# A change to a kernel

A Trainium2 kernel in raw Bass. Each change is traced through the code before it is run; then its result is given, and at the end why.

## The inputs

From the reference program:

~~~python
kernel_name = 'mk_macaron_d1_jaxref_r8_05fe4f'
~~~

The reference program's inputs, by name, type and shape:

~~~text
L0_attn_x: float32 [8, 512, 128]
L0_attn_Wq: float32 [128, 128]
L0_attn_Wk: float32 [128, 64]
L0_attn_Wv: float32 [128, 64]
L0_attn_Wo: float32 [128, 128]
L0_attn_head_scales: float32 [8]
L0_attn_head_dirs: float32 [8, 3]
L0_ffn_gate_w: float32 [16, 128]
L0_ffn_w1: float32 [16, 128, 512]
L0_ffn_w2: float32 [16, 512, 128]
~~~

## The kernel

This version passes the check below. Parts that the changes do not touch are left out, as marked.

~~~python
from contextlib import ExitStack
import numpy as np
import concourse.bass as bass
from concourse import mybir
F32 = mybir.dt.float32
BF16 = mybir.dt.bfloat16
I32 = mybir.dt.int32
ALU = mybir.AluOpType
ACT = mybir.ActivationFunctionType
X = mybir.AxisListType.X
P = 128
B, T, D = 8, 512, 128
TOKENS = B * T
TILES = TOKENS // P
TB = T // P
H, KV, HD = 8, 4, 16
G = H // KV
# ... lines 18 to 35 left out
def constants():
# ... lines 37 to 39 left out
    def add(name, a):
# ... lines 41 to 43 left out
    add("ident", np.eye(P))
# ... lines 45 to 48 left out
    add("cos", np.concatenate([cos, cos], -1))
    add("sin", np.concatenate([-sin, sin], -1))
    add("descend", np.broadcast_to(E - np.arange(E), (P, E)))
    add("base", np.broadcast_to(np.arange(E) * CAP - 1, (P, E)))
    add("token", np.arange(TB)[None, :] * P + p[:, None])
    add("nhalf", np.full((P, TB), -0.5))
# ... lines 55 to 57 left out
    add("own_head", np.broadcast_to(own_head, (P, G, KV, 2, HD)))
    add("repeat", (np.arange(H * SINKS)[None, :] % SINKS) == row)
# ... lines 60 to 63 left out
    addh("identb", np.eye(P))
# ... lines 65 to 87 left out
class Count:
# ... lines 89 to 95 left out
    def value(self):
        at = self.base + self.local
        return at if self.turn is None else self.turn * self.per + at
# ... lines 99 to 101 left out
class Bank:
    def __init__(self):
        self.last = None
    def take(self, eng, i, sem, reads, wait=lambda eng, s, value: eng.wait_ge(s, value)):
        if self.last is not None:
            s, value, at = self.last
            v = value(at if isinstance(at, int) == isinstance(i, int) else i - 1)
            if not isinstance(v, int) or v > 0:
                wait(eng, s, v)
        self.last = (sem, reads, i)
    def drain(self, eng, i):
        s, value, at = self.last
        eng.wait_ge(s, value(at if isinstance(at, int) else i - 1))
def macaron(nc, x, Wq, Wk, Wv, Wo, head_scales, head_dirs, gate_w, w1, w2, out):
# ... lines 116 to 131 left out
    with ctx:
        def sb(name, shape, dt=F32):
            return ctx.enter_context(nc.sbuf_tensor(name, shape, dt))
        def sem(name):
            return ctx.enter_context(nc.semaphore(name))
        cft = sb("cft", [P, cf.shape[1]])
        cht = sb("cht", [P, ch.shape[1]], BF16)
        tab = {k: cft[:, a:b] for k, (a, b) in at.items()}
        tab16 = {k: cht[:, a:b] for k, (a, b) in ath.items()}
        ident, identb = tab["ident"], tab16["identb"]
# ... lines 142 to 148 left out
        dirs = sb("dirs", [P, H, 3])
        hs4 = sb("hs4", [P, H])
# ... lines 151 to 193 left out
        roped = sb("roped", [P, TB, H + KV, HD])
        rtmp = sb("rtmp", [P, TB, H + KV, HD])
        dprod = sb("dprod", [P, TB, H, 3])
        dsum = sb("dsum", [P, TB, H])
        dscaled = sb("dscaled", [P, TB, H])
        part1 = sb("part1", [P, TB, H + KV, HD], BF16)
        part2 = sb("part2", [P, TB, H + KV, HD], BF16)
        rest = sb("rest", [P, TB, H + KV, HD])
# ... lines 202 to 218 left out
        on = sb("on", [P, D])
        oT = sb("oT", [P, P])
        sc = [ctx.enter_context(nc.psum_tensor(f"sc{i}", [P, 2, 512], F32)) for i in range(2)]
        b4, b5, b6, b7 = (ctx.enter_context(nc.psum_tensor(f"b{i}", [P, 512], F32)) for i in (4, 5, 6, 7))
        hid = [sc[0][:, 0, 0:CAP], sc[0][:, 1, 0:CAP], sc[1][:, 0, 0:CAP], sc[1][:, 1, 0:CAP]]
# ... lines 224 to 274 left out
        a_qkv_copied = sem("a_qkv_copied")
        a_roped = sem("a_roped")
        a_bent = sem("a_bent")
# ... lines 278 to 307 left out
        def wait(eng, s, value):
            if not isinstance(value, int) or value > 0:
                eng.wait_ge(s, value)
        def wait_apart(eng, s, value):
            if isinstance(value, int):
# ... lines 313 to 315 left out
            eng.wait_ge(s, value)
        def has(i, n):
            return not isinstance(i, int) or 0 <= i < n
        def sweep(eng, step, start, lo, hi, stop, counts=()):
            for i in range(start, lo):
                step(i)
            with eng.Fori(lo, hi) as i:
                for c, per in counts:
                    c.enter(i - lo, per)
                step(i)
            for c, per in counts:
                c.leave(hi - lo)
            for i in range(hi, stop):
                step(i)
        def sweep2(eng, step, start, lo, hi, stop, counts=()):
            for i in range(start, lo):
                step(i, i // 2, i % 2)
            with eng.Fori(lo // 2, hi // 2) as j:
                for c, per in counts:
                    c.enter(j - lo // 2, per)
                for u in range(2):
                    step(j * 2 + u, j, u)
            for c, per in counts:
                c.leave((hi - lo) // 2)
            for i in range(hi, stop):
                step(i, i // 2, i % 2)
        R_LO, R_HI = 2, B - 2
        E_LO, E_HI = 1, PAIRS - 1
        E2_LO, E2_HI = 2, PAIRS - 2
        def last_batch(b):
            return isinstance(b, int) and b == B
        def tiles(n, k):
            return xall[:, bass.ds(n, k), :]
        def rotate(v, link, u):
            half, h = HD // 2, H + KV
            two = slice(2 * u, 2 * u + 2)
            v.tensor_tensor(roped[:, two], qkv[:, two], cos4[:, two].unsqueeze(2).to_broadcast([P, 2, h, HD]), ALU.mult)
            v.tensor_tensor(rtmp[:, two, :, 0:half], qkv[:, two, :, half:], sin4[:, two, 0:half].unsqueeze(2).to_broadcast([P, 2, h, half]), ALU.mult)
            link(v.tensor_tensor(rtmp[:, two, :, half:], qkv[:, two, :, 0:half], sin4[:, two, half:].unsqueeze(2).to_broadcast([P, 2, h, half]), ALU.mult))
            v.tensor_tensor(roped[:, two], roped[:, two], rtmp[:, two], ALU.add).then_inc(a_roped, 1)
        block = ctx.enter_context(nc.Block())
        @block.sync
        def _(sp):
            sp.dma_start(xall[:, 0:TB, :], x_b[0]).then_inc(x_in[0], 16)
            sp.dma_start(cft[:, :], cf_d).then_inc(tables_in, 16)
            sp.dma_start(gw[:, :], gate_w).then_inc(tables_in, 16)
            sp.dma_start(cht[:, :], ch_d).then_inc(tables_in, 16)
            sp.dma_start(fresh[:], fresh_d).then_inc(fresh_in, 16)
            sp.dma_start(xall[:, TB:2 * TB, :], x_b[1]).then_inc(x_in[1], 16)
            for b in range(2, B):
                if b == 4:
                    sp.wait_ge(fresh_in, 16)
                    for a in range(PAIRS):
                        sp.dma_start(slots_p[0][a], fresh[:]).then_inc(fresh_out[0], 16)
                sp.wait_ge(x_in[b % 2], 16 * (b // 2))
                sp.dma_start(xall[:, TB * b:TB * (b + 1), :], x_b[b]).then_inc(x_in[b % 2], 16)
            for i in range(2):
                sp.dma_start(w1s[i][:, :], w1[i]).then_inc(w1_in[i], 16)
                sp.dma_start(w2s[i][:], w2_e[i]).then_inc(w2_in[i], 16)
            sp.dma_start(wqkv[:, 0:D], Wq).then_inc(weights_in, 16)
            sp.dma_start(wqkv[:, D:D + KV * HD], Wk).then_inc(weights_in, 16)
            sp.dma_start(wqkv[:, D + KV * HD:2 * D], Wv).then_inc(weights_in, 16)
            sp.dma_start(wo[:, :], Wo).then_inc(weights_in, 16)
            sp.dma_start(dirs[:].rearrange("p h c -> p (h c)"),
                         head_dirs.rearrange("h c -> (h c)").unsqueeze(0).to_broadcast([P, H * 3])).then_inc(weights_in, 16)
            sp.dma_start(hs4[:, :], head_scales.unsqueeze(0).to_broadcast([P, H])).then_inc(weights_in, 16)
            sp.dma_start(kT[KR:KR + MR].rearrange("r k t p -> r k (t p)"), ones_d).then_inc(weights_in, 16)
            def experts(phase):
                g0 = PAIRS * phase
                for s in range(2):
                    sp.wait_ge(scattered[s], 16 * TB * 4 * (1 + phase))
                sp.wait_ge(fresh_out[phase], 16 * PAIRS)
                sp.dma_start(rows[:, 0], slots_p[phase][0]).then_inc(rows_in, 16)
                if phase == 0:
                    sp.dma_start(x1_d, x_rows).then_inc(x_copied, 16)
                def step(p):
                    g = p + g0
                    first_pair, last_pair = isinstance(p, int) and p == 0, isinstance(p, int) and p == PAIRS - 1
                    if not last_pair:
                        sp.wait_ge(rows_in, (g + 1) * 16)
                        sp.dma_start(rows[:, bass.ds(p + 1, 1)], slots_p[phase][bass.ds(p + 1, 1)].rearrange("a p c w -> p a c w")).then_inc(rows_in, 16)
                    if not first_pair:
                        sp.wait_ge(e_yps[1], g)
                        sp.dma_start(w2s[1][:], w2_e[bass.ds(p * 2 + 1, 1)].rearrange("e p c d -> (e p) c d")).then_inc(w2_in[1], 16)
                    if last_pair and phase == 1:
                        return
                    nxt = 0 if last_pair else p * 2 + 2
                    sp.wait_ge(e_hid, (g * 2 + 1) * FC)
                    sp.dma_start(w1s[0][:, :], w1[bass.ds(nxt, 1)].rearrange("e p f -> (e p) f")).then_inc(w1_in[0], 16)
                    sp.wait_ge(e_hid, (g * 2 + 2) * FC)
                    sp.dma_start(w1s[1][:, :], w1[bass.ds(nxt + 1, 1)].rearrange("e p f -> (e p) f")).then_inc(w1_in[1], 16)
                    sp.wait_ge(e_yps[0], g + 1)
                    sp.dma_start(w2s[0][:], w2_e[bass.ds(nxt, 1)].rearrange("e p c d -> (e p) c d")).then_inc(w2_in[0], 16)
                sweep(sp, step, 0, E_LO, E_HI, PAIRS)
                if phase == 0:
                    sp.wait_ge(e_yps[1], PAIRS)
                    sp.dma_start(w2s[1][:], w2_e[1]).then_inc(w2_in[1], 16)
            experts(0)
            sp.wait_ge(x_copied, 16)
            for u in range(2):
                sp.wait_ge(e_scattered[u], 16 * PC * PAIRS // 2)
            for b in range(B):
                wait(sp, x1_in, 16 * b)
                sp.dma_start(xall[:, TB * b:TB * (b + 1), :], x1_b[b]).then_inc(x1_in, 16)
            for a in range(PAIRS):
                sp.dma_start(slots_p[1][a], fresh[:]).then_inc(fresh_out[1], 16)
            for b in range(B):
                sp.wait_ge(x_added, TB * (b + 1))
                sp.dma_start(out_b[b], xall[:, TB * b:TB * (b + 1), :]).then_inc(out_written, 16)
            experts(1)
            for u in range(2):
                sp.wait_ge(e_scattered[u], 16 * PC * PAIRS)
        @block.tensor
# ... lines 429 to 437 stand in the diff
            def r_turn(g, i, g_of):
                bank4.take(pe, i, r_xnT, lambda i: g_of(i) + 1)
                for t in range(TB):
                    pe.wait_ge(r_xn, g * TB + (t + 1))
                    last = turn(b4[:, P * t:P * (t + 1)], xn[:, t, :], ident)
                last.then_inc(r_turned, 1)
            def r_logit(g, i, g_of, bank, ps):
                pe.wait_ge(r_xnT, g + 1)
                bank.take(pe, i, r_diff, lambda i: g_of(i) + 1)
                for t in range(TB):
                    last = mm(ps[:, E * t:E * (t + 1)], xnT[:, t, :], gwT[:, :], start=(t == 0), stop=(t == TB - 1), skip_group_check=True)
                last.then_inc(r_logits, 1)
            def r_ranks(g, i, g_of):
                pe.wait_ge(r_onehot, g + 1)
                bank7.take(pe, i, r_based, lambda i: g_of(i) + 1)
                mm(b7[:, 0:TB * E], tab16["upto"], onehot[:].rearrange("p t e -> p (t e)"), start=True, stop=False, skip_group_check=True)
                for t in range(TB):
                    last = mm(b7[:, E * (t + 1):E * (TB + 1)].rearrange("p (t e) -> p t e", e=E), tab16["ones"],
                              onehot[:, t:t + 1, :].to_broadcast([P, TB - t, E]), start=False, stop=(t == TB - 1), skip_group_check=True)
                last.then_inc(r_rank, 1)
            def route_step(k, j, u):
                if has(k + 1, B):
                    r_turn(k + 1, k, lambda i: i + 1)
                if has(k, B):
                    r_ranks(k, k, lambda i: i)
                if has(k + 1, B):
                    r_logit(k + 1, k, lambda i: i + 1, bank5, b5)
            sweep2(pe, route_step, -1, R_LO, R_HI, B)
            def experts(phase):
                g0 = PAIRS * phase
                def turn_in(p):
                    g = p + g0
                    wait(pe, e_rows, (max(g - 2, g0) if isinstance(p, int) else g - 2) * PC)
                    for c in range(PC):
                        pe.wait_ge(e_xn, g * PC + (c + 1))
                        last = turn(b4[:, P * c:P * (c + 1)] if c < 4 else b5[:, 0:P], en[:, c, :], ident)
                    last.then_inc(e_turned, 1)
                def up(p, a):
# ... lines 476 to 479 left out
                    for f in range(FC):
                        wait(pe, e_gelu, (g * 2 + a - 1) * FC + f + 1)
                        mm(hid[f], w1s[a][:, P * f:P * (f + 1)], enT[:, :, HALF * a:HALF * (a + 1)],
                           start=True, stop=True).then_inc(e_hid, 1)
                def down(p, a):
# ... lines 485 to 487 left out
                    for f in range(FC):
                        pe.wait_ge(e_gelu, (g * 2 + a) * FC + f + 1)
                        last = mm(yps[a], w2s[a][:, f, :], hT[a][:, f, :], start=(f == 0), stop=(f == FC - 1))
                    last.then_inc(e_yps[a], 1)
                def turn_back(p):
# ... lines 493 to 499 left out
                    for c in range(PC):
                        last = turn(b4[:, P * c:P * (c + 1)] if c < 4 else b5[:, 0:P], yT[:, c, :], ident)
                    last.then_inc(e_back, 1)
                def step(p):
# ... lines 504 to 509 left out
                    if has(p + 1, PAIRS):
                        turn_in(p + 1)
                        if isinstance(p, int) and p == -1:
                            warm(3)
                    elif has(p, PAIRS):
# ... lines 515 to 517 left out
                    if has(p - 1, PAIRS) and not (isinstance(p, int) and p == PAIRS - 1):
                        turn_back(p - 1)
                pe.wait_ge(scattered[1], 16 * TB * 4 * (1 + phase))
                warm(8)
# ... lines 522 to 534 left out
            warm(8)
            def a_turn(bb, b):
                bank6.take(pe, b, a_xnT, lambda b: b + 4)
                for t in range(TB):
                    pe.wait_ge(a_xn, bb * TB + (t + 1))
                    last = turn(b6[:, P * t:P * (t + 1)], an[:, t, :], ident)
                last.then_inc(a_turned, 1)
            def a_project(bb, b, half):
                pe.wait_ge(a_xnT, bb + 1)
                bank6.take(pe, b, a_qkv_copied, lambda b: (b + 2) * 2 + half + 1)
                for u in range(2):
                    last = mm(b6[:, 2 * D * u:2 * D * (u + 1)], anT[:, 2 * half + u, :], wqkv[:, :],
                              start=(u == 0), stop=(u == 1), skip_group_check=True)
                last.then_inc(a_qkv, 1)
            def turn_q(n, t, bb, b, d):
                pe.wait_ge(a_stacked, bb * 2 + (t // 2 + 1))
                bank4.take(pe, b, q_copied, lambda b: b * TB + d + 1)
                for h in range(H):
                    last = turn(b4h[0:KR, P * h:P * (h + 1)], qs[:, t, h, :], identb)
                last.then_inc(q_turned, 1)
            def turn_k(n, t, b, d):
                bank4.take(pe, b, k_copied, lambda b: b * TB + d + 1)
                for j in range(KV):
                    last = turn(b4h[0:KR, P * j:P * (j + 1)], ks[:, t, j, :], identb)
                last.then_inc(k_turned, 1)
            def scores(n, t):
                pe.wait_ge(k_copied, n + 1)
                lo = 0 if t else P
                for h in range(2):
                    wait(pe, st_exp, n * 2 + h - 3)
                    for jj in range(2):
                        j = 2 * h + jj
                        bank = sc[h][:, jj, :].rearrange("p (g k) -> p g k", g=G)
                        for g in range(G):
                            last = mm(bank[:, g, lo:2 * P], qT[0:KR, j, g, t, :],
# ... lines 570 to 572 left out
            def sink_scores(t, b):
                bank7.take(pe, b, ps_diff, lambda b: b * ST + t)
                cols = b7[:, 0:H * SINKS].rearrange("p (h s) -> p h s", s=SINKS)
                if t == 1:
                    mm(cols, identb, tab16["sink1"].unsqueeze(1).to_broadcast([P, H, SINKS]), start=True, stop=False, skip_group_check=True)
                for h in range(H):
                    last = mm(cols[:, h, :], qT[0:KR, h // G, h % G, t, :], kT[0:KR, h // G, 0, 0:SINKS],
                              start=(t > 1 and h == 0), stop=(h == H - 1), skip_group_check=True)
                last.then_inc(sink_ready, 1)
            def turned_scores(n, t, h, more):
# ... lines 583 to 585 left out
                for jj in range(2):
                    j = 2 * h + jj
                    bank = sc[h][:, jj, :].rearrange("p (b g q) -> p b g q", b=2, g=G)
                    lo = 0 if t else 1
                    mm(bank[:, lo:], identb, tab16["turned_window"].rearrange("p (b q) -> p b q", b=2)[:, lo:].unsqueeze(2).to_broadcast([P, 2 - lo, G, P]),
                       start=True, stop=False, skip_group_check=True)
                    for kb in range(lo, 2):
                        last = mm(bank[:, kb], kT[:, j, t - 1 + kb, :], qT[:, j, :, t, :], start=False, stop=(kb == 1), skip_group_check=True)
                last.then_inc(st_ready, 1)
            def turn_max(n, b, d):
                pe.wait_ge(nm_split, n + 1)
                bank6.take(pe, b, nm_copied, lambda b: b * TB + d + 1)
                for g in range(G):
                    last = turn(b6h[KR:KR + MR, P * g:P * (g + 1)], nm3[:, g].rearrange("p k c -> p (k c)"), identb)
                last.then_inc(nm_turned, 1)
            def turn_sinks(t, bb, b):
                pe.wait_ge(ps_exp, bb * ST + t)
                bank6.take(pe, b, ps_copied, lambda b: b * ST + t if t < ST else b * ST)
                turn(b6[0:H * SINKS, 0:P], psk[t % 2][:, :], ident).then_inc(ps_turned, 1)
            def sink_values(b):
                bank7.take(pe, b, a_vsink, lambda b: b + 1, wait_apart)
                pe.wait_ge(v_copied, b * TB + 1)
                mm(b7[0:H * SINKS, 0:P], tab["repeat"][0:SINKS, :],
                   vaug[0:SINKS, 0].rearrange("p j c -> p (j c)"), start=True, stop=True).then_inc(a_vs, 1)
            def values(n, t, h, bb):
# ... lines 611 to 613 left out
                pe.wait_ge(st_exp, n * 2 + h + 1)
                first = 0 if t else 1
                for kb in range(first, 2):
                    for j in (2 * h, 2 * h + 1):
                        last = mm(b5[2 * HD * j:2 * HD * (j + 1), 0:G * P], vaug[:, t - 1 + kb, j, :],
                                  probs[t % 2][:, j, kb].rearrange("p g q -> p (g q)"),
                                  start=(kb == first), stop=(t == 0 and kb == 1), skip_group_check=True)
                if h == 1:
                    if t:
                        pe.wait_ge(ps_copied, bb * ST + t)
                        pe.wait_ge(a_vsink, bb + 1)
                        for g in range(G):
                            last = mm(b5[:, P * g:P * (g + 1)], vsink[:, g, :], pskT[:, :], start=False, stop=(g == G - 1), skip_group_check=True)
                    last.then_inc(pv_ready, 1)
            def turn_sums(n, b, d):
                pe.wait_ge(u_copied, n + 1)
                bank6.take(pe, b, o_normed, lambda b: b * TB + d + 1)
                for g in range(G):
                    last = turn(b6[:, P * g:P * (g + 1)], ou[:, g, :], ident)
                last.then_inc(u_turned, 1)
            def turn_out(n, b, d):
                pe.wait_ge(o_normed, n + 1)
                bank4.take(pe, b, o_copied, lambda b: b * TB + d + 1)
                turn(b4[:, 0:P], on[:, :], ident).then_inc(o_turned, 1)
            def project(n, b, d):
                pe.wait_ge(o_copied, n + 1)
                bank7.take(pe, b, x_added, lambda b: b * TB + d + 1)
                mm(b7[:, 0:D], oT[:, :], wo[:, :], start=True, stop=True).then_inc(wo_ready, 1)
            def step(b):
                for t in range(TB):
                    k = b * TB + t
                    c, d, e, f = k + 1, k + 2, k - 1, k - 2
                    tc, td, te = (t + 1) % TB, (t + 2) % TB, (t - 1) % TB
                    be, bd = b + (t - 1) // TB, b + (t + 2) // TB
                    if t == 1 and has(b, B):
# ... lines 649 to 660 stand in the diff
                        turned_scores(k, t, 0, has(c, TILES))
                    if has(e, TILES):
# ... lines 663 to 668 stand in the diff
                        r_logit(b - 2 + B, b, lambda i: i - 2 + B, bank7, b7)
                    if t == (1 if last_batch(b) else 2) and has(b - 2, B):
# ... lines 671 to 676 stand in the diff
                        values(e, te, 1, be)
                    if t == 3 and has(b - 1, B):
                        r_turn(b - 1 + B, b, lambda i: i - 1 + B)
                    if has(f, TILES):
                        project(f, b, t - 2)
                    if t < 2 and has(b + 2, B):
                        a_project(b + 2, b, t)
                        if t == 1 and isinstance(b, int) and b == -2:
                            warm(5)
                    if t == 3 and has(b + 3, B):
                        a_turn(b + 3, b)
                        if isinstance(b, int) and b < -1:
                            warm(2 if b == -3 else 5)
            for b in range(-3, B + 2):
                step(b)
            pe.wait_ge(st_exp, 2 * TILES)
            pe.wait_ge(u_copied, TILES)
            bank4.drain(pe, 0)
            bank6.drain(pe, 0)
            bank7.drain(pe, 0)
            experts(1)
        @block.scalar
        def _(act):
            act.wait_ge(gw_turned, 1)
            nc.scalar.copy(gwT[:, :], b6[:, 0:E]).then_inc(gw_copied, 1)
            def normalise(n0, dst, r, nb, done, which=range(TB)):
                for t in which:
                    nc.scalar.activation(dst[:, t, :], tiles(n0 + t, 1).rearrange("p a d -> p (a d)"), ACT.Identity,
                                         scale=r[:, t:t + 1], bias=nb[:, t:t + 1]).then_inc(done, 1)
            def r_norm_wait(g):
                wait_apart(act, r_turned, g)
                wait_apart(act, r_shift, g + 1)
            def r_copy(g):
                act.wait_ge(r_turned, g + 1)
                wait(act, r_logits, g)
# ... lines 712 to 751 left out
            def a_norm_wait(bb):
                wait_apart(act, a_turned, bb)
                wait_apart(act, a_shift, bb + 1)
            def qkv_copy(bb, half):
                act.wait_ge(a_qkv, bb * 2 + half + 1)
                wait(act, a_roped, bb * 2)
                ps = b6[:, :].rearrange("p (u h d) -> p u h d", u=2, d=HD)
                nc.scalar.copy(qkv[:, 2 * half:2 * half + 2], ps[:, :, 0:H + KV])
                nc.scalar.copy(vall[:, bass.ds(bb * TB + 2 * half, 2)].rearrange("p u k d -> p u (k d)"),
                               b6[:, :].rearrange("p (u c) -> p u c", u=2)[:, :, D + KV * HD:]).then_inc(a_qkv_copied, 1)
            def step(b):
                for t in range(TB):
# ... lines 764 to 766 left out
                    if has(f, TILES):
                        act.wait_ge(pv_ready, f + 1)
                        wait(act, u_turned, f)
                        nc.scalar.copy(ou[:].rearrange("p g q -> p (g q)"), b5[:, 0:G * P]).then_inc(u_copied, 1)
# ... lines 771 to 778 left out
                    for h in range(2):
                        if has(k, TILES):
                            act.wait_ge(st_ready, k * 2 + h + 1)
                            wait(act, pv_ready, k - 1)
                            if t:
                                nc.scalar.activation(probs[t % 2][:, 2 * h:2 * h + 2].rearrange("p j b g q -> p j (b g q)"),
                                                     sc[h][:], ACT.Exp).then_inc(st_exp, 1)
                            else:
                                nc.scalar.activation(probs[0][:, 2 * h:2 * h + 2, 1].rearrange("p j g q -> p j (g q)"),
                                                     sc[h][:, :, G * P:2 * G * P], ACT.Exp).then_inc(st_exp, 1)
# ... lines 789 to 809 left out
                    if has(c, TILES):
                        act.wait_ge(nm_turned, c + 1)
                        nc.scalar.copy(qT[KR:KR + MR, :, :, tc, :].rearrange("r k g q -> r g k q"),
                                       b6h[KR:KR + MR, 0:G * P].rearrange("r (g q) -> r g q", g=G).unsqueeze(2).to_broadcast([MR, G, KV, P])).then_inc(nm_copied, 1)
# ... lines 814 to 833 left out
        def _(dve):
            v = nc.vector
            chain = Count(vec_chain)
            def link(ins, wait=wait):
                ins.then_inc(vec_chain, 1)
                wait(dve, vec_chain, chain.up())
            def mark(ins):
                ins.then_inc(vec_chain, 1)
# ... lines 842 to 845 left out
            def fresh_ranks():
                v.tensor_copy(base[:, :], tab["base"])
                link(v.tensor_copy(tok_now[:, :], tab["token"]))
            def means(n0, st, m, ve, done):
                for t in range(TB):
                    ins = v.bn_stats(st[:, t, :], tiles(n0 + t, 1).rearrange("p a d -> p (a d)"))
                link(ins, wait_apart)
                for t in range(TB):
                    ins = v.bn_aggr(m[:, t, :], st[:, t, :])
                link(ins)
                v.tensor_scalar(ve[:, :], m[:, :, 1], EPS, None, ALU.add).then_inc(done, 1)
            def shift(m, r, nb, done):
                v.scalar_tensor_tensor(nb[:, :], m[:, :, 0], -1.0, r[:, :], ALU.mult, ALU.mult).then_inc(done, 1)
# ... lines 859 to 862 left out
            def r_route(g, s, before, ps, norm=None):
                m, r = (mv[s], rstd[s]) if norm is None else norm
                logits = ps[:, 0:TB * E].rearrange("p (t e) -> p t e", e=E)
                dve.wait_ge(r_logits, g + 1)
                largest = mark(v.tensor_reduce(lmax[:, :], logits, X, ALU.max))
                need(largest)
                v.tensor_tensor(ldiff[:], logits, lmax[:, :].unsqueeze(2).to_broadcast([P, TB, E]), ALU.subtract).then_inc(r_diff, 1)
                dve.wait_ge(r_diff, g + 1)
                candidates = mark(v.scalar_tensor_tensor(cand[:], ldiff[:], 0.0, tab["descend"].unsqueeze(1).to_broadcast([P, TB, E]), ALU.is_equal, ALU.mult))
                need(candidates)
                chosen = mark(v.tensor_reduce(first[:, :], cand[:], X, ALU.max))
                need(chosen)
                v.tensor_tensor(onehot[:], cand[:], first[:, :].unsqueeze(2).to_broadcast([P, TB, E]), ALU.is_equal).then_inc(r_onehot, 1)
# ... lines 876 to 879 left out
                v.tensor_scalar(tok_now[:, :], tok_now[:, :], float(T), None, ALU.add)
            def r_place(g, s):
                dve.wait_ge(r_exp, g + 1)
                mark(v.tensor_reduce(lsum[:, :], lexp[:], X, ALU.add))
                dve.wait_ge(r_rank, g + 1)
                placed = mark(v.tensor_tensor(place[:], b7[:, 0:TB * E].rearrange("p (t e) -> p t e", e=E),
                                              base[:, :].unsqueeze(1).to_broadcast([P, TB, E]), ALU.add))
                v.tensor_scalar(limit[:, :], first[:, :], -float(CAP), float((E + 1) * CAP), ALU.mult, ALU.add)
                need(placed)
                own = mark(v.tensor_tensor(place[:], place[:], onehot[:], ALU.mult))
                v.tensor_tensor(base[:, :], b7[:, TB * E:(TB + 1) * E], base[:, :], ALU.add).then_inc(r_based, 1)
                doubled = mark(v.tensor_scalar(lsum[:, :], lsum[:, :], 2.0, None, ALU.mult))
                need(own)
                slotted = mark(v.tensor_reduce(slot[:, :], place[:], X, ALU.add))
# ... lines 894 to 896 left out
                link(v.tensor_tensor(valid[:, :], slot[:, :], limit[:, :], ALU.is_lt))
                link(v.scalar_tensor_tensor(slot[:, :], slot[:, :], NOWHERE, valid[:, :], ALU.subtract, ALU.mult))
                v.tensor_scalar(slot_i[s][:, :], slot[:, :], NOWHERE, None, ALU.add).then_inc(r_slots, 1)
            def route_step(k, j, u):
                if has(k + 1, B):
                    r_shift_of(k + 1, (u + 1) % 2)
                if has(k, B):
                    r_route(k, u, j * (16 * TB), b5)
# ... lines 905 to 911 left out
            def experts(phase):
                g0 = PAIRS * phase
                def norm(p):
# ... lines 915 to 917 left out
                    for c in range(PC):
                        r = rows[:, bass.ds(p, 1), c, :].rearrange("p a w -> p (a w)")
                        v.tensor_scalar(en[:, c, :], r[:, 0:D], r[:, MEAN:MEAN + 1], r[:, RSTD:RSTD + 1], ALU.subtract, ALU.mult).then_inc(e_xn, 1)
                def copy_in(p):
# ... lines 922 to 925 left out
                    v.tensor_copy(enT[:, 4, :], b5[:, 0:P]).then_inc(e_xT, 1)
                def add_back(p, u, before):
# ... lines 928 to 932 left out
                    for c in range(PC):
                        v.scalar_tensor_tensor(yrow[u][:, c, :], b4[:, P * c:P * (c + 1)] if c < 4 else b5[:, 0:P],
                                               r[:, c, WEIGHT:WEIGHT + 1], r[:, c, 0:D], ALU.mult, ALU.add).then_inc(e_rows, 1)
                def step(p, j, u):
                    if has(p + 1, PAIRS):
                        norm(p + 1)
                        copy_in(p + 1)
                    if has(p - 1, PAIRS):
                        add_back(p - 1, (u + 1) % 2, j + (u - 1) + g0 // 2)
                sweep2(dve, step, -1, E2_LO, E2_HI, PAIRS + 1)
            experts(0)
            dve.wait_ge(weights_in, 16 * N_WEIGHTS)
            v.tensor_scalar(wqkv[:, 0:D], wqkv[:, 0:D], SCALE, None, ALU.mult)
            v.tensor_scalar(hs4[:, :], hs4[:, :], 1.0 / SCALE, None, ALU.mult).then_inc(weights_scaled, 1)
            dve.wait_ge(weights_scaled, 1)
            fresh_ranks()
            def maxima(n, t, b):
                for h in range(2):
                    wait_apart(dve, s_ready, n * 2 + h + 1)
                    lo = 0 if t else P
                    for i in range(H // 2):
                        ins = v.tensor_tensor_reduce(junk[:, H // 2 * h + i, lo:], sc[h][:, i // G, 2 * P * (i % G) + lo:2 * P * (i % G + 1)], tab16["window"][:, lo:],
                                                     scale=1.0, scalar=MASKED, op0=ALU.add, op1=ALU.max, accum_out=mx[:, H // 2 * h + i:H // 2 * h + i + 1])
                    ins.then_inc(s_maxed, 1)
                sinks = b7[:, 0:H * SINKS].rearrange("p (h s) -> p h s", s=SINKS)
                if t:
                    dve.wait_ge(sink_ready, b * ST + t)
                    link(v.tensor_reduce(nsink[:, :], sinks, X, ALU.max, negate=True))
                    link(v.scalar_tensor_tensor(nm[:, :], mx[:, :], -1.0, nsink[:, :], ALU.mult, ALU.min))
                else:
                    dve.wait_ge(s_maxed, n * 2 + 2)
                    link(v.tensor_scalar(nm[:, :], mx[:, :], -1.0, None, ALU.mult))
                wait(dve, nm_turned, n)
                m3 = nm3[:].rearrange("p g k c -> p k g c")
                mg = nm[:, :].rearrange("p (k g) -> p k g", g=G)
                rg = nrest[:, :].rearrange("p (k g) -> p k g", g=G)
                link(v.tensor_copy(m3[:, :, :, 0], mg))
                link(v.tensor_tensor(rg, mg, m3[:, :, :, 0], ALU.subtract))
                link(v.tensor_copy(m3[:, :, :, 1], rg))
                v.tensor_tensor(m3[:, :, :, 2], rg, m3[:, :, :, 1], ALU.subtract).then_inc(nm_split, 1)
# ... lines 973 to 989 stand in the diff
                if half == 0:
# ... lines 991 to 996 stand in the diff
                for t in (2 * half, 2 * half + 1):
                    v.tensor_copy(q5[:, t, :, 0:3, :], part1[:, t, 0:H].unsqueeze(2).to_broadcast([P, H, 3, HD]))
                    v.tensor_copy(q5[:, t, :, 3:5, :], part2[:, t, 0:H].unsqueeze(2).to_broadcast([P, H, 2, HD]))
                    v.tensor_copy(k5[:, t, :, 1:6:2, :], part1[:, t, H:].unsqueeze(2).to_broadcast([P, KV, 3, HD]))
                    ins = v.tensor_copy(k5[:, t, :, 0:5:4, :], part2[:, t, H:].unsqueeze(2).to_broadcast([P, KV, 2, HD]))
                ins.then_inc(a_stacked, 1)
            def add(n):
                dve.wait_ge(wo_ready, n + 1)
                xf = tiles(n, 1).rearrange("p a d -> p (a d)")
                v.tensor_tensor(xf, b7[:, 0:D], xf, ALU.add).then_inc(x_added, 1)
            def output(n):
                dve.wait_ge(u_turned, n + 1)
                o5 = b6[:, 0:G * P].rearrange("p (g j u d) -> p g j u d", g=G, u=2, d=HD)
                link(v.reciprocal(rden[:], o5[:, :, :, 1, 0]))
                wait(dve, o_turned, n)
                v.tensor_tensor(on[:, :].rearrange("p (j g d) -> p g j d", g=G, d=HD), o5[:, :, :, 0],
                                rden[:].unsqueeze(3).to_broadcast([P, G, KV, HD]), ALU.mult).then_inc(o_normed, 1)
            def step(b):
                for t in range(TB):
                    k = b * TB + t
                    c, f = k + 1, k - 2
                    if t == 1 and has(b, B):
                        dve.wait_ge(a_vs, b + 1)
                        wait(dve, pv_ready, b * TB)
                        v.tensor_tensor(vsink[:], b7[0:H * SINKS, 0:P].unsqueeze(1).to_broadcast([H * SINKS, G, P]),
                                        tab["own_head"][0:H * SINKS, :].rearrange("p (g c) -> p g c", g=G), ALU.mult).then_inc(a_vsink, 1)
                    if t == 2 and has(b + 3, B):
                        dve.wait_ge(a_rstd, b + 4)
                        shift(amv, arstd, anbias, a_shift)
                    if has(c, TILES):
                        maxima(c, (t + 1) % TB, b)
                    if has(f, TILES):
                        output(f)
# ... lines 1030 to 1036 stand in the diff
                    if t == 1:
                        if has(b + 3, B):
# ... lines 1039 to 1045 stand in the diff
                            r_place(b - 2 + B, b % 2)
                        if has(b - 1, B):
                            dve.wait_ge(x_added, b * TB)
                            dve.wait_ge(r_xn, (b - 1 + B) * TB)
                            means((b - 1) * TB, stats, mv[0], veps, r_var)
# ... lines 1051 to 1061 stand in the diff
                step(b)
            experts(1)
        @block.gpsimd
        def _(pool):
            gp = nc.gpsimd
            chain = Count(pool_chain)
            def link(ins):
                ins.then_inc(pool_chain, 1)
                pool.wait_ge(pool_chain, chain.up())
            gp.memset(vaug[:, :, :, HD:2 * HD], 1.0)
            pool.wait_ge(tables_in, 48)
            def rstds(g, ve, r, var, done):
                pool.wait_ge(var, g + 1)
                gp.tensor_tensor(r[:, :], ve[:, :], tab["nhalf"], ALU.pow).then_inc(done, 1)
            def scatter(g, s, phase, which=range(TB)):
                wait_apart(pool, r_slots, g + 1)
                wait_apart(pool, r_payx, g + 1)
                for t in which:
                    gp.indirect_dma_start(out=slots_d[phase], out_offset=bass.IndirectOffsetOnAxis(ap=slot_i[s][:, t:t + 1], axis=0),
                                          in_=pay[s][:, t, :], in_offset=None, bounds_check=E * CAP - 1, oob_is_err=False).then_inc(scattered[s], 16)
            def route_step(k, j, u):
                if has(k + 2, B):
                    rstds(k + 2, veps, rstd[u], r_var, r_rstd)
                if has(k, B):
                    if isinstance(k, int) and k == 0:
                        pool.wait_ge(fresh_out[0], 16 * PAIRS)
                    scatter(k, u, 0)
            sweep2(pool, route_step, -2, R_LO, R_HI, B)
            def experts(phase):
                g0 = PAIRS * phase
                to = out_rows if phase else x1_d
                def step(p, j, u):
                    for c in range(PC):
                        wait_apart(pool, e_rows, (p + g0) * PC + (c + 1))
                        gp.indirect_dma_start(out=to, out_offset=bass.IndirectOffsetOnAxis(ap=ytok[u][:, c:c + 1], axis=0),
                                              in_=yrow[u][:, c, :], in_offset=None, bounds_check=TOKENS - 1, oob_is_err=False).then_inc(e_scattered[u], 16)
                sweep2(pool, step, 0, E2_LO, E2_HI, PAIRS)
            pool.wait_ge(x_copied, 16)
# ... lines 1100 to 1106 stand in the diff
                for t in range(TB):
                    k = b * TB + t
                    d = k + 2
                    if has(d, TILES):
                        pool.wait_ge(a_qkv_copied, (b + (t + 2) // TB) * 2 + 2)
                        wait(pool, pv_ready, k)
                        gp.tensor_copy(vaug[:, (t + 2) % TB, :, 0:HD], vall[:, bass.ds(d, 1)].rearrange("p a k d -> p (a k) d")).then_inc(v_copied, 1)
                    if t == 1 and has(b + 3, B):
                        rstds(b + 3, aveps, arstd, a_var, a_rstd)
                    if t == 1 and has(b + 2, B):
                        rope(b + 2)
                    if t < 3 and 0 <= b - 3 < B - 2:
                        scatter(b - 3 + B, (b - 1) % 2, 1, (t + 1,))
                    if t == 2 and last_batch(b):
                        scatter(b - 2 + B, 0, 1, (0,))
                    if t == 2 and has(b - 1, B):
                        rstds(b - 1 + B, veps, rstd[0], r_var, r_rstd)
                    if t == 3 and isinstance(b, int) and b == 1:
                        pool.wait_ge(fresh_out[1], 16 * PAIRS)
                    if t == 3 and has(b - 2, B):
                        scatter(b - 2 + B, b % 2, 1, (0,) if b < B else (1, 2, 3) if last_batch(b) else range(TB))
            for b in range(-3, B + 2):
                step(b)
            pool.wait_ge(out_written, 16 * B)
            experts(1)
ROUTE_LINKS = 12
_INS = ["L0_attn_x", "L0_attn_Wq", "L0_attn_Wk", "L0_attn_Wv", "L0_attn_Wo", "L0_attn_head_scales", "L0_attn_head_dirs",
        "L0_ffn_gate_w", "L0_ffn_w1", "L0_ffn_w2"]
def kernel(**inputs):
    import numpy as _np
    import concourse.bacc as _bacc
    from concourse import mybir as _mybir
    from concourse.bass_utils import run_bass_kernel_spmd as _run
    nc = _bacc.Bacc("TRN2", target_bir_lowering=False, num_devices=1)
    arrays, args = {}, []
    for name in _INS:
        a = _np.ascontiguousarray(inputs[name])
        arrays[f"in_{name}"] = a
# ... lines 1145 to 1149 left out
~~~

## The check

Each version is built for the chip and then run in the instruction-level simulator with its race detector on. The run must end, and the outputs must be finite and agree with the reference within bounds. A version can fail by a data race, a semaphore race, a deadlock, NaN or inf, wrong values, a read of memory that it has not written, or a refusal by the build. The simulator fills memory that was never written with NaN and refuses most reads of bytes that still belong to an earlier tile.

## Change 1, to the kernel above

~~~diff
--- before.py
+++ after.py
@@ -429,9 +429,9 @@
         def _(pe):
             mm, turn = nc.tensor.matmul, nc.tensor.transpose
             bank4, bank5, bank6, bank7 = Bank(), Bank(), Bank(), Bank()
-            def warm(n):
+            def warm(n, into=sc[1][:, 1, :]):
                 for _ in range(n):
-                    mm(sc[1][:, 1, :], identb, cht[:, 0:512], start=True, stop=True)
+                    mm(into, identb, cht[:, 0:512], start=True, stop=True)
             pe.wait_ge(tables_in, 48)
             bank6.take(pe, 0, gw_copied, lambda i: 1)
             turn(b6[:, 0:E], gw[:, :], ident[0:E, 0:E]).then_inc(gw_turned, 1)
@@ -649,12 +649,16 @@
                         sink_values(b)
                     if has(c, TILES):
                         scores(c, tc)
+                        if c == 0:
+                            warm(2, b5[:, :])
                         if tc:
                             sink_scores(tc, b)
                     if has(e, TILES) and te:
                         turn_sinks(te, be, b)
                     if has(d, TILES):
                         turn_q(d, td, bd, b, t + 2)
+                        if d < 2:
+                            warm(4, b5[:, :])
                     if has(f, TILES):
                         turn_sums(f, b, t - 2)
                     if has(k, TILES):
@@ -663,6 +667,8 @@
                         values(e, te, 0, be)
                     if has(d, TILES):
                         turn_k(d, td, b, t + 2)
+                        if d < 2:
+                            warm(4, b5[:, :])
                     if has(k, TILES):
                         turned_scores(k, t, 1, has(c, TILES))
                     if t == 0 and has(b - 2, B):
@@ -671,6 +677,8 @@
                         r_ranks(b - 2 + B, b, lambda i: i - 2 + B)
                     if has(c, TILES):
                         turn_max(c, b, t + 1)
+                        if c < 2:
+                            warm(3, b5[:, :])
                     if has(f, TILES):
                         turn_out(f, b, t - 2)
                     if has(e, TILES):
@@ -973,17 +981,30 @@
                 if t:
                     wait(dve, ps_exp, b * ST + t - 1)
                     v.tensor_tensor(psd[:], sinks, nm[:, :].unsqueeze(2).to_broadcast([P, H, SINKS]), ALU.add).then_inc(ps_diff, 1)
-            def bend(bb):
-                dve.wait_ge(a_roped, bb * 2 + 2)
-                q3 = roped[:, :, 0:H, 0:3]
-                d4 = dirs[:].unsqueeze(1).to_broadcast([P, TB, H, 3])
-                link(v.tensor_tensor(dprod[:], q3, d4, ALU.mult))
-                link(v.tensor_reduce(dsum[:], dprod[:], X, ALU.add))
-                link(v.tensor_tensor(dscaled[:], dsum[:], hs4[:, :].unsqueeze(1).to_broadcast([P, TB, H]), ALU.mult))
-                link(v.tensor_tensor(dprod[:], dscaled[:].unsqueeze(3).to_broadcast([P, TB, H, 3]), d4, ALU.mult))
-                link(v.tensor_tensor(q3, q3, dprod[:], ALU.add))
-                link(v.tensor_copy(part1[:], roped[:]))
-                v.tensor_tensor(rest[:], roped[:], part1[:], ALU.subtract).then_inc(a_bent, 1)
+            def bend(bb, two=slice(0, TB)):
+                n = two.stop - two.start
+                q3 = roped[:, two, 0:H, 0:3]
+                d4 = dirs[:].unsqueeze(1).to_broadcast([P, n, H, 3])
+                link(v.tensor_tensor(dprod[:, two], q3, d4, ALU.mult))
+                link(v.tensor_reduce(dsum[:, two], dprod[:, two], X, ALU.add))
+                link(v.tensor_tensor(dscaled[:, two], dsum[:, two], hs4[:, :].unsqueeze(1).to_broadcast([P, n, H]), ALU.mult))
+                link(v.tensor_tensor(dprod[:, two], dscaled[:, two].unsqueeze(3).to_broadcast([P, n, H, 3]), d4, ALU.mult))
+                link(v.tensor_tensor(q3, q3, dprod[:, two], ALU.add))
+                link(v.tensor_copy(part1[:, two], roped[:, two]))
+                return v.tensor_tensor(rest[:, two], roped[:, two], part1[:, two], ALU.subtract)
+            def first_half():
+                dve.wait_ge(a_qkv_copied, 1)
+                rotate(v, link, 0)
+                dve.wait_ge(a_roped, 1)
+                link(bend(0, slice(0, 2)))
+                link(v.tensor_copy(part2[:, 0:2], rest[:, 0:2]))
+                stack_half(0)
+            def second_half():
+                dve.wait_ge(a_roped, 2)
+                bend(0, slice(2, TB)).then_inc(a_bent, 1)
+                dve.wait_ge(a_bent, 1)
+                link(v.tensor_copy(part2[:, 2:TB], rest[:, 2:TB]))
+                stack_half(1)
             q5 = qs[:].rearrange("p t h (s d) -> p t h s d", s=NP)
             k5 = ks[:].rearrange("p t h (s d) -> p t h s d", s=NP)
             def stack(bb, half):
@@ -991,6 +1012,8 @@
                     dve.wait_ge(a_bent, bb + 1)
                     link(v.tensor_copy(part2[:], rest[:]))
                 wait(dve, k_turned, (bb - 1) * TB + 2 * half + 2)
+                stack_half(half)
+            def stack_half(half):
                 two = slice(2 * half, 2 * half + 2)
                 v.tensor_tensor(q5[:, two, :, 5, :], rest[:, two, 0:H], part2[:, two, 0:H], ALU.subtract)
                 v.tensor_tensor(k5[:, two, :, 2, :], rest[:, two, H:], part2[:, two, H:], ALU.subtract)
@@ -1030,7 +1053,7 @@
                     if t == 1 and last_batch(b):
                         r_place(b - 2 + B, b % 2)
                     if t == 0:
-                        if has(b + 1, B):
+                        if has(b + 1, B) and b + 1:
                             stack(b + 1, 0)
                         if has(b - 2, B):
                             r_route(b - 2 + B, b % 2, 16 * TB * (4 + (b - 2) // 2), b7, (mv[0], rstd[0]))
@@ -1039,7 +1062,7 @@
                             dve.wait_ge(x1_in, (b + 4) * 16)
                             wait(dve, a_xn, (b + 3) * TB)
                             means((b + 3) * TB, astats, amv, aveps, a_var)
-                        if has(b + 1, B):
+                        if has(b + 1, B) and b + 1:
                             stack(b + 1, 1)
                     if t == 2:
                         if has(b - 2, B) and not last_batch(b):
@@ -1051,11 +1074,12 @@
                     if t == 3:
                         if has(b - 1, B):
                             r_shift_of(b - 1 + B, 0)
-                        if isinstance(b, int) and b == -2:
-                            dve.wait_ge(a_qkv_copied, 2)
-                            rotate(v, link, 1)
-                        if has(b + 2, B):
-                            bend(b + 2)
+                        if b == -2:
+                            first_half()
+                            second_half()
+                        elif has(b + 2, B):
+                            dve.wait_ge(a_roped, (b + 2) * 2 + 2)
+                            bend(b + 2).then_inc(a_bent, 1)
                     if has(f, TILES):
                         add(f)
             for b in range(-3, B + 2):
@@ -1100,7 +1124,7 @@
             experts(0)
             def rope(bb):
                 wait(pool, a_bent, bb)
-                for u in range(1 if isinstance(bb, int) and bb == 0 else 2):
+                for u in range(0 if bb else 1, 2):
                     pool.wait_ge(a_qkv_copied, bb * 2 + u + 1)
                     rotate(gp, link, u)
             def step(b):
~~~

### Trace

1. The diff in order.
 - `warm(n, into=...)`: PE filler matmuls may now target another bank.
 - `scores`: `warm(2, b5)` when c == 0.
 - `turn_q`, `turn_k`: `warm(4, b5)` when d < 2.
 - `turn_max`: `warm(3, b5)` when c < 2.
 - `bend` takes a slice `two`, loses its wait on `a_roped` and its increment of `a_bent`, and returns its last instruction.
 - `first_half` and `second_half` are new on Vector; they touch `qkv`, `roped`, `rtmp`, `dprod`, `dsum`, `dscaled`, `part1`, `part2`, `rest`, `qs`, `ks`, `a_roped`, `a_bent`, `a_stacked`.
 - `stack` is split, with `stack_half(half)`.
 - `stack(b + 1, 0/1)` is skipped for b + 1 == 0.
 - At t == 3, b == -2 calls both halves; other batches wait and bend.
 - `rope`: for bb == 0 the pool now rotates u = 1 only, formerly u = 0 only.

2. Warm matmuls into b5: do they meet a reader? The first is at k = -2 (b = -1, t = 2), d = 0, after `turn_q(0)`, whose `pe.wait_ge(a_stacked, bb * 2 + (t // 2 + 1))` is a wait for 1. That increment comes from `stack_half(0)`, issued on Vector after `experts(0)`, whose last `add_back` read b5. VectorE is a strict FIFO queue, and linked waits stand in between. So the expert readers of b5 are finished.

3. The last warm is at k = 0, c = 1. The first `values` into b5 is for e = 0, at k = 1, later in PE order; TensorE matmuls complete in program order. Its kb = 1 matmuls have `start=(kb == first)` true, so the filler does not accumulate into them. ACT reads b5 only after `act.wait_ge(pv_ready, f + 1)`. Router logits of phase 1 use bank7, b7. No access to b5 overlaps the fillers. `b5[:, :]` is one bank of 512 fp32, the same shape as the old target.

4. `bend` with slices: `roped[:, two, 0:H, 0:3]` is [P, n, H, 3], and `dprod[:, two]` is [P, n, H, 3]. n is 2, 2 or 4. `dsum[:, two]` is [P, n, H]. The broadcasts use n. The shapes agree.

5. `a_bent` counts: the old bend(0) gave 1. Now only `second_half` increments for batch 0, giving 1, and `.then_inc(a_bent, 1)` on bend(1) gives 2. `stack(1, 0)` waits for 2. Pool's `rope(1)` waits for 1, met by the last reader of `roped` in the second half; the first half's readers are linked earlier. This balances.

6. `stack` for batch 0: `wait(dve, k_turned, (0 - 1) * 4 + 2 * half + 2)` is -2 or 0, so nothing was waited for, and dropping it loses nothing. `a_stacked` gets one increment per `stack_half`, 2 for batch 0. `stack(1, 0)` still follows at b = 0. `part2[:, 0:2]` is linked before `stack_half(0)` reads it, and `rest[:, 0:2]` is linked through `link(bend(0, slice(0, 2)))`. `stack_half`, `q5` and `k5` are bound before the step loop calls them.

7. Input of `rotate(v, link, 0)`: `dve.wait_ge(a_qkv_copied, 1)`. ACT issues `qkv_copy(0, 0)` first and attaches the increment to the second copy of that half; ACT is strict FIFO, so `qkv[:, 0:2]` has landed. ACT's copy of half 1 writes `qkv[:, 2:4]`, disjoint. `qkv_copy(1, ·)` waits for `a_roped` 2, which needs both rotations.

8. Pool and Vector write `roped` and `rtmp` in slices 2:4 and 0:2. These are disjoint, and the scratch is sliced by `two` as well.

9. `a_roped` for batch 0: `rotate` ends with `.then_inc(a_roped, 1)` whoever runs it. The two increments come from Vector (u = 0) and from the pool (u = 1). The old bend waited only for 2, which needs both. Now `first_half` has `dve.wait_ge(a_roped, 1)`. Can the pool's increment be the one that meets it?

10. What holds the pool: at b = -2, t = 1 it runs `rstds(1, ...)`, which needs Vector's `means` for batch 1 at b = -2, t = 1, then `rope(0)`. There, `wait(pool, a_bent, 0)` emits nothing and `pool.wait_ge(a_qkv_copied, 2)` depends on ACT and PE. PE's `a_project(0, -2, 1)` needs `a_xnT` and the copy of half 0. ACT's `wait(act, a_roped, bb * 2)` is for 0, so it emits nothing. None of these waits follows Vector's rotation at t == 3.

11. What holds Vector: after `means` at t = 1 it waits for `a_rstd` 2 at t = 2, issues `shift`, and at t = 3 waits for `a_qkv_copied` 1. Nothing there orders it before the pool. From `a_rstd` 2 onwards both engines run free, each on its own rotation. Either increment can take `a_roped` from 0 to 1.

12. If the pool is first, value 1 is reached before Vector's final `v.tensor_tensor(roped[:, two], roped[:, two], rtmp[:, two], ALU.add)` completes. Then `bend(0, slice(0, 2))` starts with `v.tensor_tensor(dprod[:, two], q3, d4, ALU.mult)`, reading `roped[:, 0:2]`. The link in `rotate` covers the third instruction, not this add. Does FIFO order on Vector close it? The Trainium skill's page on VectorE's performance modes says the drain does not make a same-engine read after write safe without a semaphore. So the wait was the only guard on this read, and it does not identify its producer.

13. Is the pool too slow in practice? A GpSimd elementwise instruction costs about twice Vector's, so Vector may often be first. That is timing, not order: the two increments of one semaphore remain unordered with an intermediate wait between their values.

14. Remaining waits: `second_half` waits for 2, the full sum, so it is sound. Later batches are rotated by the pool only, with Vector waiting for (b + 2) * 2 + 2. There is no cycle: the pool's half 1 needs nothing from `first_half`, and Vector's wait for 2 is served by both.

15. Weighing: the b5 fillers, slices and counts close. The open fault is `dve.wait_ge(a_roped, 1)`, which either Vector's or the pool's increment can meet. The ambiguity of the wait is present in every schedule. The stale read of `roped[:, 0:2]` follows only if the pool comes first. The forecast is a semaphore race reported on `a_roped`, with a data race on `roped` as the lesser alternative.

Verdict before the run: it fails with a semaphore race (chance of passing: 9 in 100).

### Result

The version failed with a semaphore race.

~~~text
SemaphoreRace: Pool (I-8727) increments semaphore 157:a_roped from 1 to 2 and is not ordered after DVE (I-6137)'s wait for it >= 1, which can be met by DVE (I-6135) (incremented it to 1) and also by this update: on hardware the wait may pass after either.
~~~

## Trying a fix

Steps 9 to 12 found it. DVE's wait I-6137 is the `dve.wait_ge(a_roped, 1)` of `first_half`; I-6135 is Vector's closing add. Pool's I-8727, which takes `a_roped` from 1 to 2, needs placing after I-6135's increment.

~~~diff
--- before.py
+++ after.py
@@ -1123,9 +1123,12 @@
             pool.wait_ge(x_copied, 16)
             experts(0)
+            def link_behind(ins):
+                link(ins)
+                pool.wait_ge(a_roped, 1)
             def rope(bb):
                 wait(pool, a_bent, bb)
                 for u in range(0 if bb else 1, 2):
                     pool.wait_ge(a_qkv_copied, bb * 2 + u + 1)
-                    rotate(gp, link, u)
+                    rotate(gp, link if bb else link_behind, u)
             def step(b):
                 for t in range(TB):
~~~

For batch 0 the pool's closing add now waits for `a_roped` 1, which only Vector can supply, so the wait of `first_half` has one producer. Counts stay as they were. A deadlock is the new risk, but Vector's first rotation needs only `a_qkv_copied` 1 and the pool's `rstds(1, ...)`, issued before `rope(0)`. A fault hidden behind this one, in the fillers or the split stacking, is the remaining doubt. Chance of passing: 88 in 100.

The patched version passed the check.

The run confirms that the counts and waits close in the simulator; it was not run on a chip. The patch cures the fault; for batch 0 it gives up the overlap of Pool's closing add with Vector's rotation, while Pool's multiplies stay free. "needs only `a_qkv_copied` 1 and the pool's `rstds(1, ...)`" is false: Vector's queue first meets other waits, such as `x1_in` 32, though no printed one follows `rope(0)`.

## Why change 1 failed

An increment that a `>=` wait did not count is safe when it is ordered after that wait, which the message finds missing, or after the increments that the wait counted, which is what the patch supplies. It races when it is ordered after neither and the wait can also be met by it, as the message says of this one. Before the change two engines fed `a_roped` for batch 0 as well, but `bend` waited only for `bb * 2 + 2`, the full sum.

On a chip, Pool first would leave `bend` reading `roped` with no completion wait on the add. The Trainium skill's VectorE performance-modes page says the drain does not make that safe, but its measured stale cases are a tile's tail and a per-partition scalar, not this strided read. Actual damage is unclear; not run.

The trace in hindsight. The forecast was right, and steps 9 to 12 decided it. Recounted: the `k_turned` targets -2 and 0, the first filler at k = -2, the last at k = 0, and `a_rstd` 2 all hold. The result settles step 13's doubt: with DVE incrementing first, the check still objects. The lesser alternative in step 15, a data race on `roped`, was not reported; the patched version keeps `dve.wait_ge(a_roped, 1)` as the guard on that read and leaves it one producer. Its pass also supports closing the b5 fillers, slices and `a_bent` counts in the simulator. Steps 2 and 3 could not check the omitted Scalar lines, so step 3's claim that ACT reads b5 only after the `pv_ready` wait rests on the printed lines alone.

To carry over. When work that increments one semaphore is split between two engines, list every wait on it: a wait for the full sum is sound, while a new wait for a partial value that can be met by either engine's increment cannot tell which engine finished, unless the other engine's increment is ordered behind that wait or behind the counted increment, or the engine's own result gets its own chain semaphore.
